# A change to a kernel

A Trainium2 kernel in raw Bass. Each change is traced through the code before it is run; then its result is given, and at the end why.

## The inputs

The reference program's inputs, by name, type and shape:

~~~text
x: float32 [16, 128, 1024]
ctx_4096: float32 [16, 128, 1024]
g_xattn: float32 [1]
g_ffn: float32 [1]
L0_xattn_weight: float32 [128, 128, 3]
L0_ffn_gate_w: float32 [1024, 8]
L0_ffn_up_w: float32 [1024, 2048]
L0_ffn_down_w: float32 [2048, 1024]
L0_ffn_fc1_w: float32 [1024, 512]
L0_ffn_fc2_w: float32 [512, 1024]
L0_ffn_expert_w: float32 [512, 512]
L0_ffn_ln_gamma: float32 [1024]
L0_ffn_ln_beta: float32 [1024]
~~~

## The kernel

This version passes the check below. Parts that the changes do not touch are left out, as marked.

~~~python
from contextlib import ExitStack
import concourse.bass as bass
from concourse import mybir
ALU = mybir.AluOpType
ACT = mybir.ActivationFunctionType
AX = mybir.AxisListType
F32 = mybir.dt.float32
F16 = mybir.dt.float16
BF16 = mybir.dt.bfloat16
I32 = mybir.dt.int32
RMAX = bass.bass_isa.ReduceOp.max
RADD = bass.bass_isa.ReduceOp.add
P = 128
LN_EPS = 1e-5
COS_EPS = 1e-8
LOG_ACT = 10
# ... lines 17 to 21 left out
def flamingo_block(nc, x, ctx, g_xattn, g_ffn, w_xattn, w_gate, w_up, w_down, w_fc1, w_fc2,
                   w_expert, ln_gamma, ln_beta, out):
    B, C, T = x.shape
    INT = w_up.shape[1]
# ... lines 26 to 28 left out
    IT = INT // P
    LT = LAT // P
    BB = 4
    NB = B // BB
    TOK = BB * C
    UT = LT + IT
    HALF = T // 2
    G = 3
    NR = 4
    CH = T // 32
    UIN = 16
    with ExitStack() as es:
        def sb(name, shape, dt):
            return es.enter_context(nc.sbuf_tensor(name, shape, dt))
        def ps(name, shape):
            return es.enter_context(nc.psum_tensor(name, shape, F32))
# ... lines 45 to 51 stand in the diff
        up_raw = big[:, :].rearrange("p (k i) -> p k i", k=KB)
        dn = big[:, :].bitcast(F16).rearrange("p (c s h) -> p c s h", c=IT, s=2)
# ... lines 54 to 56 left out
        w2 = w2_raw[:, :, :].bitcast(F16).rearrange("p l (s h) -> p l s h", s=2)
        gate = sb("gate", [P, KB, 2 * NE], F16)
# ... lines 59 to 71 left out
        gam = lgb[:, LT * TOK:LT * TOK + T]
        bet = lgb[:, LT * TOK + T:]
        ring_f = sb("ring", [P, NR, T], F32)
        ring = ring_f[:, :, :].bitcast(F16).rearrange("p r (s k i) -> p r s k i", s=2, k=KB)
        wx_raw = ring_f[:, 3, 0:G * P]
        gate_raw = ring_f[:, 3, G * P:G * P + KB * NE].rearrange("p (k e) -> p k e", k=KB)
# ... lines 78 to 80 left out
        work = sb("work", [P, 2, T], F32)
        hi_tmp = work[:, 1, :].bitcast(F16).rearrange("p (b h) -> p b h", b=2)
        y = sb("y", [P, T], F32)
# ... lines 84 to 98 stand in the diff
        x_buf = [work[:, 0, :], work[:, 1, :], x_tail[:, 0, :], x_tail[:, 1, :]]
        prod_first = [w2_raw[:, 2, :], w2_raw[:, 3, :]]
# ... lines 101 to 126 left out
        rs = sb("rs", [P, 3, 2], F32)
        LX, L1, LY = range(3)
# ... lines 129 to 131 left out
        rs_x = sb("rs_x", [P, 2, BB], F32)
# ... lines 133 to 146 left out
        e_in, f2_in, f1_in, gb_in = sem("e_in"), sem("f2_in"), sem("f1_in"), sem("gb_in")
        upraw_in = [sem(f"upraw_in{k}") for k in range(KB)]
        dnraw_in = [sem(f"dnraw_in{k}") for k in range(IT)]
        x_in = [sem(f"x_in{k}") for k in range(2)]
# ... lines 151 to 153 left out
        u_in = [sem(f"u_in{k}") for k in range(2)]
        shift_out = sem("shift_out")
        sim_in = [sem(f"sim_in{k}") for k in range(2)]
        fc1_out = [sem(f"fc1_out{k}") for k in range(LT)]
        ring_in = [sem(f"ring_in{k}") for k in range(NR)]
        stg_out = [sem(f"stg_out{k}") for k in range(NR)]
        simrow_out, edge_out = sem("simrow_out"), sem("edge_out")
        out_done = sem("out_done")
# ... lines 162 to 174 left out
        dn_rdy = [sem(f"dn_rdy{k}") for k in range(2)]
        prod1, prod0 = sem("prod1"), sem("prod0")
        prod_used = sem("prod_used")
        part_rdy = sem("part_rdy")
        pads_rdy = sem("pads_rdy")
        sums_done, s0_rdy, nrm_rdy, simo_rdy = sem("sums_done"), sem("s0_rdy"), sem("nrm_rdy"), sem("simo_rdy")
        first_col_rdy, next_col_done = sem("first_col_rdy"), sem("next_col_done")
        var_rdy = [sem(f"var_rdy{k}") for k in range(3)]
        std_rdy = [sem(f"std_rdy{k}") for k in range(3)]
        rs_rdy = [sem(f"rs_rdy{k}") for k in range(3)]
        f_hi, f_rdy = sem("f_hi"), sem("f_rdy")
        p_done, comb, left_sum = sem("p_done"), sem("comb"), sem("left_sum")
        xn_rdy, tr_done, xt_hi, xt_rdy = sem("xn_rdy"), sem("tr_done"), sem("xt_hi"), sem("xt_rdy")
        home_rdy = sem("home_rdy")
        up_done, up_evac = sem("up_done"), sem("up_evac")
        relu_rdy, sq_hid, h_hi, h_rdy = sem("relu_rdy"), sem("sq_hid"), sem("h_hi"), sem("h_rdy")
        l_hi, l_rdy = sem("l_hi"), sem("l_rdy")
        gate_done, rw_rdy = sem("gate_done"), sem("rw_rdy")
# ... lines 193 to 206 stand in the diff
        SCALE_T = 12
        DN_SPLIT = {12: (0, 2), 13: (2, 4), 14: (4, 6), 15: (6, 8), 16: (8, 9), 17: (9, 10), 18: (10, 11),
# ... lines 209 to 218 stand in the diff
            return lgb[:, LT * TOK + (c - IT + 2) * T:LT * TOK + (c - IT + 3) * T]
        block = es.enter_context(nc.Block())
        @block.sync
        def _(sp):
            def ahead(value):
                return value if isinstance(value, int) else sp.snap(sp.to_reg(value))
# ... lines 225 to 230 stand in the diff
                    sp.wait_ge(prod_used, 2 * q)
                sp.dma_start(scr[0], ctx[bass.ds(q, 1)].rearrange("o p t -> p (o t)"))\
                    .then_inc(ctx_in, 16)
            def store_sims(m):
                sp.wait_ge(simo_rdy, m + 1)
                first = BB * T * m
                sp.dma_start(side_dram[bass.ds(first + 2, BB * T)].rearrange("(c t) -> c t", t=32), simo[:, 0, :])\
                    .then_inc(simrow_out, 16)
                sp.dma_start(self_dram[bass.ds(first, BB * T)].rearrange("(c t) -> c t", t=32), simo[:, 1, :])\
                    .then_inc(simrow_out, 16)
            def store_first_sims():
                sp.wait_ge(simo_rdy, 1)
                sp.dma_start(side_dram[2:2 + BB * T].rearrange("(c t) -> c t", t=P), sums_0[:, 1, 0:P])\
# ... lines 244 to 295 stand in the diff
                sp.wait_ge(edge_out, 16)
                if j >= 2:
# ... lines 298 to 300 left out
                    sp.wait_ge(gate_w_rdy, 1)
                sims_into(j, b)
# ... lines 303 to 310 stand in the diff
                        sp.wait_ge(up_done, UT * n + t - NR + 1)
                    if first and t < LT:
                        sp.wait_ge(fc1_out[t], 16)
                    elif first:
# ... lines 315 to 320 stand in the diff
                            load_ctx(m, 0)
                            sp.wait_ge(home_rdy, BB * m - 1)
                            load_x(m, 0, 0)
                            if not first:
# ... lines 325 to 337 stand in the diff
                .then_inc(g_in, 16)
            sp.dma_start(ctx_first[:, 0, :], ctx[0]).then_inc(ctx_first_in[0], 16)
            load_x(0, 0, 0)
            load_x(0, 1, 1)
# ... lines 342 to 357 left out
            for j in range(2, BB):
                first_unfold(j)
                first_sims(j)
                for k in (UP_ORDER[0:3], UP_ORDER[3:8])[j - 2]:
                    if k == KB - 2:
                        sp.wait_ge(fc1_rdy, LT)
                    if k == 0:
# ... lines 365 to 384 stand in the diff
            def products(m, j):
                q = BB * m + j
# ... lines 387 to 394 stand in the diff
                pool.tensor_tensor(scr[0], scr[0], scr[0], ALU.mult).then_inc(prod0, 1)
# ... lines 396 to 411 stand in the diff
                pool.tensor_tensor(home[:, j, :], work[:, j % 2, :], bet, ALU.add).then_inc(home_rdy, 1)
            def dn_lo(c):
# ... lines 414 to 416 left out
                pool.tensor_tensor(dn[:, c, LO, :], dn_raw(c), dn[:, c, HI, :], ALU.subtract)\
                    .then_inc(dn_rdy[1], 1)
# ... lines 419 to 441 left out
            pool.drain().then_inc(pads_rdy, 1)
# ... lines 443 to 450 left out
            for j in range(BB):
                pool.wait_ge(f_hi, j + 1)
                pool.tensor_tensor(fp[j][:, 1, 1:T + 1], scr[j % 2], fp[j][:, 0, 1:T + 1], ALU.subtract)\
                    .then_inc(f_rdy, 1)
# ... lines 455 to 460 left out
            def keep_first(j):
# ... lines 462 to 464 left out
                pool.tensor_scalar(home[:, j, :], x_buf[j], 1.0, 1.0, ALU.mult, ALU.mult)\
                    .then_inc(home_rdy, 1)
# ... lines 467 to 476 left out
            def up_half(n, first=False):
                for j in range(BB):
# ... lines 479 to 481 left out
                            .then_inc(amax_all, 1)
# ... lines 483 to 492 stand in the diff
                    pool.wait_ge(gb_in, 32)
                    pool.tensor_scalar(gam, gam, th[:, 1:2], 1.0, ALU.mult, ALU.mult)
                    pool.tensor_scalar(bet, bet, th[:, 1:2], 1.0, ALU.mult, ALU.mult)
                    pool.drain()
                    for k in range(BB):
                        pool.tensor_tensor(home[:, k, :], home[:, k, :], bet, ALU.add)
            def down_half(n, phase_a):
                for j in range(BB if phase_a else BB - 1):
                    finish(n, j)
                    if phase_a:
                        keep(n + 1, j)
            up_half(0, first=True)
            down_half(0, True)
            with pool.Fori(1, NB - 1) as n:
                up_half(n)
                down_half(n, True)
            down_half(NB - 1, False)
        @block.scalar
        def _(act):
            def std(k, q):
                act.wait_ge(var_rdy[k], q + 1)
                act.activation(sd[:, k, 1:2], sd[:, k, 0:1], ACT.Sqrt).then_inc(std_rdy[k], 1)
# ... lines 515 to 539 stand in the diff
                act.wait_ge(rs_rdy[L1], q + 1)
                act.activation(scr[j % 2 if first else 0], x_buf[j] if first else work[:, j % 2, :],
                               ACT.Identity, bias=rs[:, L1, 1:2], scale=rs[:, L1, 0:1]).then_inc(xn_rdy, 1)
            def xt_his(m, j, h):
                bank = first_turn_bank(j, h) if isinstance(m, int) and m == 0 else psP[:, h, :]
                act.wait_ge(tr_done, 2 * (BB * m + j) + h + 1)
                act.activation(xT[:, 4 * h:4 * h + 4, 0, P * j:P * j + P],
                               bank.rearrange("p (k t) -> p k t", k=4), ACT.Copy).then_inc(xt_hi, 1)
            def finish(n, j):
                q = BB * n + j
                std(LY, q)
# ... lines 551 to 559 stand in the diff
                    act.wait_ge(out_done, 16 * (BB * n + j))
                act.activation(y[:, :], psS[:, :], ACT.Copy, scale=c_s).then_inc(s_evac, 1)
            def up_half(n, phase_a, first=False):
                m = n + 1
                for t in range(UT):
                    if first and t < NR:
                        for it in range(NR * t, NR * t + NR):
# ... lines 567 to 571 left out
                    if first and t == LT + 8:
                        for k in range(NR):
                            act.wait_ge(stg_out[k], 16 * (IT // NR))
                    act.wait_ge(up_done, UT * n + t + 1)
# ... lines 576 to 579 left out
                    else:
                        i = IT * n + t - LT
                        buf = hbuf[:, t % 2, :]
                        if t >= LT + 2:
                            act.wait_ge(h_rdy, i - 1)
                        act.activation(buf, bank, ACT.Relu, scale=2.0 ** HID_SHIFT).then_inc(relu_rdy, 1)
                        act.wait_ge(sq_hid, i + 1)
# ... lines 587 to 594 stand in the diff
                        for l in range(*W2_SPLIT.get(t, (0, 0))):
# ... lines 596 to 611 left out
            def dn_split_hi(c):
                act.wait_ge(scale_rdy, 5)
                if c >= 2:
                    act.wait_ge(dn_rdy[c % 2], c // 2)
                act.activation(dn[:, c, HI, :], dn_raw(c), ACT.Copy, scale=wsc[:, WDN:WDN + 1])\
                    .then_inc(dn_hi, 1)
            def tile_hi(it):
                act.wait_ge(scale_rdy, 3)
                if it >= NR:
                    act.wait_ge(stg_out[it % NR], 16 * (it // NR))
                act.activation(staging[:, it % NR, 0, :, :], up_raw[:, :, P * it:P * it + P], ACT.Copy,
                               scale=wsc[:, WUP:WUP + 1]).then_inc(stg_hi, 1)
            def tile_out(it):
                act.wait_ge(stg_rdy, it + 1)
                act.dma_start(pair_dram[LT + it], staging[:, it % NR].rearrange("p s k i -> p (s k i)"))\
                    .then_inc(stg_out[it % NR], 16)
# ... lines 628 to 652 stand in the diff
                        yh = y[:, HALF * h:HALF * h + HALF]
                        act.activation(yh, yh, ACT.Identity, bias=rs[:, LY, 1:2], scale=rs[:, LY, 0:1])\
                            .then_inc(nrm_half, 1)
                    for h in range(2):
                        act.wait_ge(fin_half, h + 1)
                        act.dma_start(out[B - 1][:, HALF * h:HALF * h + HALF], y[:, HALF * h:HALF * h + HALF])\
                            .then_inc(out_done, 16)
            def up_squares(k):
# ... lines 661 to 664 left out
                elif n == 1:
                    act.wait_ge(u_in[0], UIN)
                act.activation(squares[n % 2], up_raw[:, k, :], ACT.Square).then_inc(sq_rdy, 1)
            def w2_evac(l):
                act.wait_ge(w2_done, l + 1)
                if l == 2:
                    act.wait_ge(part_rdy, 1)
# ... lines 672 to 682 left out
            ctx_squares(0)
# ... lines 684 to 694 stand in the diff
                act.wait_ge(eT_done, k + 1)
                act.activation(ET[:, k, :], up_bank[k], ACT.Copy).then_inc(eT_rdy, 1)
            act.wait_ge(scale_rdy, 1)
            act.wait_ge(wxT_done, 1)
            act.activation(wx[:, :, 0, :], psM[:, 0:G * P].rearrange("p (g o) -> p g o", g=G), ACT.Copy,
                           scale=wsc[:, WX:WX + 1]).then_inc(wx_hi, 1)
            act.activation(gate[:, :, 0:NE], gate_raw, ACT.Copy, scale=wsc[:, WG:WG + 1]).then_inc(gate_hi, 1)
# ... lines 702 to 705 left out
            act.wait_ge(part_rdy, 1)
            for t in range(LT):
                act.activation(fc1_staging[:, t, 0], fc1_raw[:, :, P * t:P * t + P], ACT.Copy,
                               scale=wsc[:, WF1:WF1 + 1]).then_inc(fc1_hi, 1)
# ... lines 710 to 730 left out
            act.wait_ge(tr_done, 2 * BB)
            act.wait_ge(rs_rdy[L1], BB)
            for b in range(2):
                act.wait_ge(u_in[b], 2 * UIN)
            act.wait_ge(home_rdy, BB)
# ... lines 736 to 743 left out
        def _(dve):
            def half_stats(k, src, h):
                dve.bn_stats(st[:, k, h, :], src[:, HALF * h:HALF * h + HALF])
            def stats(k, src, mvk, sdk, halves=(0, 1)):
# ... lines 748 to 752 left out
                dve.tensor_scalar(sdk[:, 0:1], mvk[:, 1:2], LN_EPS, None, ALU.add).then_inc(var_rdy[k], 1)
# ... lines 754 to 767 left out
            def normalise(k, q, src, scale, halves=(0, 1)):
                stats(k, src, mv[:, k, :], sd[:, k, :], halves)
                scale_bias(k, q, scale, mv[:, k, :], sd[:, k, :], rs[:, k, :])
            def sum_products(m, j, which):
                first = isinstance(m, int) and m == 0
                q = BB * m + j
                if which == 1:
                    dve.wait_ge(prod1, q + 1)
                    if j == 0 and not (isinstance(m, int) and m <= 1):
                        dve.wait_ge(out_done, 16 * BB * (m - 1))
                    src = prod_first[j % 2] if first else sides_a[:, 0:T]
                else:
                    dve.wait_ge(prod0, q + 1)
                    src = ctx_first[:, j, :] if first else scr[0]
                dve.transpose(y[:, :], src).then_inc(prod_used, 1)
                dve.drain()
                dve.tensor_reduce(part[:, which, CH * j:CH * j + CH],
                                  y[:, :].rearrange("p (c a) -> p c a", a=32), AX.X, ALU.add)
                if which == 0 and j == BB - 1:
                    dve.drain().then_inc(part_rdy, 1)
                else:
                    dve.drain()
            def cosines(m):
# ... lines 791 to 810 left out
                if not (isinstance(m, int) and m == 0):
                    dve.wait_ge(simrow_out, 32 * m)
# ... lines 813 to 815 left out
            def first_cosines():
# ... lines 817 to 820 left out
                dve.drain().then_inc(part_rdy, 1)
# ... lines 822 to 839 left out
                dve.reciprocal(nt_0[:, :, 0:P], nt_0[:, :, 0:P])
# ... lines 841 to 850 stand in the diff
                    dve.scalar_tensor_tensor(out=fc1_staging[:, t, 1], in0=fc1_raw[:, :, P * t:P * t + P],
                                             scalar=wsc[:, WF1:WF1 + 1], in1=fc1_staging[:, t, 0],
                                             op0=ALU.mult, op1=ALU.subtract).then_inc(fc1_rdy, 1)
            def combine(m, j):
                first = isinstance(m, int) and m == 0
                q = BB * m + j
                xr = x_buf[j] if first else work[:, j % 2, :]
                b = j % 2 if first else 0
                if first:
# ... lines 860 to 865 stand in the diff
                    xh = xr[:, t0:t0 + HALF]
                    left, right = scr[b][:, 0:HALF], scr[b][:, HALF:T]
# ... lines 868 to 886 left out
                    half_stats(L1, xr, h)
                    if first and j == 0 and h == 0:
# ... lines 889 to 896 stand in the diff
                    for h in range(2):
                        dve.bn_stats(st_x[:, j, h, :], x_buf[j][:, HALF * h:HALF * h + HALF])
# ... lines 899 to 904 left out
                dve.drain().then_inc(var_rdy[LX], BB)
                dve.wait_ge(std_rdy[LX], BB)
# ... lines 907 to 919 left out
                dve.drain().then_inc(rs_rdy[LX], BB)
            def xt_los(m, j, halves=(0, 1)):
                for h in halves:
                    bank = first_turn_bank(j, h) if isinstance(m, int) and m == 0 else psP[:, h, :]
                    dve.wait_ge(xt_hi, 2 * (BB * m + j) + h + 1)
                    dst = xT[:, 4 * h:4 * h + 4, :, P * j:P * j + P]
                    dve.tensor_tensor(dst[:, :, 1, :], bank.rearrange("p (k t) -> p k t", k=4),
                                      dst[:, :, 0, :], ALU.subtract).then_inc(xt_rdy, 1)
# ... lines 928 to 936 left out
            def take_r(n, j):
                q = BB * n + j
                dve.wait_ge(r_done, q + 1)
                dve.wait_ge(s_evac, q + 1)
                dve.scalar_tensor_tensor(out=y[:, :], in0=psR[:, :], scalar=rw[:, j:j + 1], in1=y[:, :],
                                         op0=ALU.mult, op1=ALU.add).then_inc(r_evac, 1)
            def y_stats(n, j):
                dve.drain()
                normalise(LY, BB * n + j, y, 1.0)
# ... lines 946 to 964 left out
            def dn_lo(c):
                dve.wait_ge(dn_hi, c + 1)
                dve.scalar_tensor_tensor(out=dn[:, c, LO, :], in0=dn_raw(c), scalar=wsc[:, WDN:WDN + 1],
                                         in1=dn[:, c, HI, :], op0=ALU.mult, op1=ALU.subtract)\
                    .then_inc(dn_rdy[0], 1)
            def tile_lo(it):
                dve.wait_ge(stg_hi, it + 1)
                dve.scalar_tensor_tensor(out=staging[:, it % NR, 1, :, :], in0=up_raw[:, :, P * it:P * it + P],
                                         scalar=wsc[:, WUP:WUP + 1], in1=staging[:, it % NR, 0, :, :],
                                         op0=ALU.mult, op1=ALU.subtract).then_inc(stg_rdy, 1)
# ... lines 975 to 977 left out
            def norm_scale(k, turn):
                dve.wait_ge(amax_all, turn)
                pow2(k, k + 1, amr[:, k:k + 1], 2.0 ** -24, 63.5)
            def up_half(n, phase_a, first=False):
                m = n + 1
                for t in range(UT):
# ... lines 984 to 987 left out
                    if t < LT:
                        dve.wait_ge(l_hi, LT * n + t + 1)
                        dve.scalar_tensor_tensor(out=lat[:, t, 1, :], in0=bank, scalar=2.0 ** LAT_SHIFT,
                                                 in1=lat[:, t, 0, :], op0=ALU.mult, op1=ALU.subtract)\
                            .then_inc(up_evac, 1)
                    else:
                        i = IT * n + t - LT
                        dve.wait_ge(relu_rdy, i + 1)
                        dve.scalar_tensor_tensor(out=hbuf[:, t % 2, :], in0=bank, scalar=0.0,
                                                 in1=hbuf[:, t % 2, :], op0=ALU.max, op1=ALU.mult)
# ... lines 998 to 1013 stand in the diff
                    if first and t == SCALE_T:
# ... lines 1015 to 1025 left out
                                dn_lo(c)
                routing(n)
# ... lines 1028 to 1053 stand in the diff
                for h in range(2):
                    yh = y[:, HALF * h:HALF * h + HALF]
# ... lines 1056 to 1080 left out
            dve.scalar_tensor_tensor(out=wx[:, :, 1, :], in0=psM[:, 0:G * P].rearrange("p (g o) -> p g o", g=G),
                                     scalar=wsc[:, WX:WX + 1], in1=wx[:, :, 0, :], op0=ALU.mult,
                                     op1=ALU.subtract).then_inc(wx_rdy, 1)
# ... lines 1084 to 1117 left out
        def _(pe):
# ... lines 1119 to 1135 left out
            def xattn(m, j, h):
                first = isinstance(m, int) and m == 0
                q = BB * m + j
                b = j % 2 if first else 0
                if h == 1:
                    pe.wait_ge(comb, 2 * q + 1)
                elif first:
                    pe.wait_ge(u_in[b], UIN * (j // 2 + 1))
                    if j == 0:
                        pe.wait_ge(wx_rdy, 1)
                        pe.wait_ge(s0_rdy, 1)
                    if j > 0:
                        pe.wait_ge(comb, 2 * j)
                else:
                    pe.wait_ge(u_in[0], UIN * (q - 1))
                    pe.wait_ge(xt_rdy, 2 * q)
                t0 = HALF * h
                for g in range(G):
                    for n, (w, v) in enumerate(((0, 0), (0, 1), (1, 0))):
                        mm = pe.matmul(psP[:, g, :], wx[:, g, w, :], U[b][:, g, v, t0:t0 + HALF],
                                       start=(n == 0), stop=(n == 2))
                mm.then_inc(p_done, 1)
            def turn(m, j):
                pe.wait_ge(xn_rdy, BB * m + j + 1)
                for h in range(2):
                    for k in range(4):
                        mm = pe.transpose(psP[:, h, P * k:P * k + P],
                                          scr[0][:, P * (4 * h + k):P * (4 * h + k) + P], ident[:, :])
                    mm.then_inc(tr_done, 1)
            def turn_first(j, h):
# ... lines 1166 to 1173 left out
                mm.then_inc(tr_done, 1)
            def up_half(n, phase_a):
                m = n + 1
                pe.wait_ge(xt_rdy, 2 * BB * m)
                for t in range(UT):
                    pe.wait_ge(ring_in[t % NR], 16 * (n * (UT // NR) + t // NR + 1))
                    if t >= NR:
                        pe.wait_ge(up_evac, UT * n + t - NR + 1)
# ... lines 1182 to 1188 left out
                    mm.then_inc(up_done, 1)
# ... lines 1190 to 1203 left out
            def shared(j, i0, i1, first=False):
                for i in range(i0, i1):
                    if first:
                        pe.wait_ge(dn_rdy[i % 2], i // 2 + 1)
                    for a, b in ((0, HI), (0, LO), (1, HI)):
                        for h in range(2):
                            mm = pe.matmul(psS[:, HALF * h:HALF * h + HALF], hT[:, i, a, P * j:P * j + P],
                                           dn[:, i, b, HALF * h:HALF * h + HALF],
                                           start=(i == 0 and a == 0 and b == HI),
                                           stop=(i == IT - 1 and a == 1))
                return mm
# ... lines 1215 to 1223 left out
            def down_half(n, phase_a, first=False):
                m = n + 1
                for j in range(BB):
                    q = BB * n + j
                    if j == 0:
                        pe.wait_ge(up_evac, UT * (n + 1) - 2)
                        pe.wait_ge(h_rdy, IT * (n + 1) - 2)
                        if first:
# ... lines 1232 to 1247 stand in the diff
                        pe.wait_ge(up_evac, UT * (n + 1))
                    if not phase_a and j == BB - 1:
                        for h in range(2):
# ... lines 1251 to 1257 stand in the diff
            for j in range(BB):
                first_sums(j)
            pe.drain().then_inc(sums_done, 1)
            pe.wait_ge(small_in, 32)
            for g in range(G):
# ... lines 1263 to 1318 left out
            up_half(NB - 1, False)
            down_half(NB - 1, False)
_INS = ["x", "ctx_4096", "g_xattn", "g_ffn", "L0_xattn_weight", "L0_ffn_gate_w", "L0_ffn_up_w",
        "L0_ffn_down_w", "L0_ffn_fc1_w", "L0_ffn_fc2_w", "L0_ffn_expert_w", "L0_ffn_ln_gamma",
        "L0_ffn_ln_beta"]
def kernel(**inputs):
# ... lines 1325 to 1331 stand in the diff
        arrays[f"in_{name}"] = a
        args.append(nc.dram_tensor(f"in_{name}", a.shape, mybir.dt.from_np(a.dtype), kind="ExternalInput").ap())
    out = nc.dram_tensor("out_rows", tuple(inputs["x"].shape), F32, kind="ExternalOutput").ap()
# ... lines 1335 to 1337 left out
~~~

## The check

Each version is built for the chip and then run in the instruction-level simulator with its race detector on. The run must end, and the outputs must be finite and agree with the reference within bounds. A version can fail by a data race, a semaphore race, a deadlock, NaN or inf, wrong values, a read of memory that it has not written, or a refusal by the build. The simulator fills memory that was never written with NaN and refuses most reads of bytes that still belong to an earlier tile.

## Change 1, to the kernel above

~~~diff
--- before.py
+++ after.py
@@ -45,7 +45,7 @@
         def sem(name):
             return es.enter_context(nc.semaphore(name))
         pair_dram = nc.dram_tensor("pair_scratch", (UT, P, 2 * KB * P), F16, kind="Internal").ap()
-        shift_dram = nc.dram_tensor("shift_scratch", (2, P, G, 2, T), F16, kind="Internal").ap()
+        shift_dram = nc.dram_tensor("shift_scratch", (BB, P, G, 2, T), F16, kind="Internal").ap()
         side_dram = nc.dram_tensor("side_scratch", (B * T + 2,), F32, kind="Internal").ap()
         self_dram = nc.dram_tensor("self_scratch", (B * T,), F32, kind="Internal").ap()
         big = sb("big", [P, IT * T], F32)
@@ -84,15 +84,17 @@
         scr_a = sb("scr", [P, T], F32)
         sides_a = sb("sides", [P, T + 2], F32)
         side_a = sb("sim_side", [P, T + 2], F32)
+        u_buf = sb("u_buf", [P, G, T], F32)
+        f_pair = sb("f_pair", [P, T + 2], F32)
         squares = [y[:, :].bitcast(BF16), sides_a[:, 0:T].bitcast(BF16)]
         hbuf = side_a[:, 0:1024].rearrange("p (b t) -> p b t", b=2)
         def as_pairs(buf):
             return buf.bitcast(F16).rearrange("p (s t) -> p s t", s=2)
         spare = [hid[:, 2 * T + (T + 2) * k:2 * T + (T + 2) * (k + 1)] for k in range(5)]
         scr = [scr_a[:, :], spare[3][:, 0:T]]
-        fp = [as_pairs(b) for b in (sides_a[:, :], spare[2], spare[0], spare[1])]
-        fp_flat = [b.bitcast(F16) for b in (sides_a[:, :], spare[2], spare[0], spare[1])]
-        U = [ring_f[:, 0:G, :].bitcast(F16).rearrange("p g (s t) -> p g s t", s=2),
+        fp = [as_pairs(b) for b in (f_pair[:, :], spare[2], spare[0], spare[1])]
+        fp_flat = [b.bitcast(F16) for b in (f_pair[:, :], spare[2], spare[0], spare[1])]
+        U = [u_buf[:, :, :].bitcast(F16).rearrange("p g (s t) -> p g s t", s=2),
              lgb[:, 0:G * T].bitcast(F16).rearrange("p (g s t) -> p g s t", g=G, s=2)]
         sim_side = [side_a[:, :], spare[4]]
         sim_self = [ring_f[:, 3, :], bet]
@@ -193,14 +195,12 @@
         s_done, r_done, s_evac, r_evac = sem("s_done"), sem("r_done"), sem("s_evac"), sem("r_evac")
         y_nrm, y_fin = sem("y_nrm"), sem("y_fin")
         r_half, nrm_half, fin_half = sem("r_half"), sem("nrm_half"), sem("fin_half")
-        SIM_T = 2
         UP_ORDER = [2, 3, 4, 5, 6, 7, 0, 1]
         UP_SQ = ((), (), (4, 5), (0, 1))
         UP_SQ_MID = ((), (2, 3), (6, 7), ())
         W2_SQ = ((0, 1, 2), (3,), (), ())
         W2_WITH = ((2,), (3,), (), ())
         SUMS_T = 16
-        LNX_T = 18
         W2_SPLIT = {4: (0, 2), 5: (2, 4)}
         DN_LOAD = {4: (0, 2), 5: (2, 5), 6: (5, 8), 7: (8, 11), 8: (11, 14), 9: (14, 16)}
         DN_SQUARE = {t + 2: c for t, c in DN_LOAD.items()}
@@ -209,10 +209,17 @@
                     19: (11, 12)}
         DN_LATE = range(12, IT)
         SIM_STEP = 3
-        S_CUTS = (9, 12)
-        S_CUTS_0, S_CUTS_00 = (10, 13), (12, 14)
-        def sim_tile(first, j):
-            return NR + SIM_STEP * j if first else SIM_T + 4 * j
+        TURN, FIRST_HALF, SECOND_HALF = range(3)
+        IN_SHARED = ({2: FIRST_HALF, 12: SECOND_HALF}, {3: TURN, 7: FIRST_HALF, 11: SECOND_HALF},
+                     {3: TURN, 7: FIRST_HALF, 11: SECOND_HALF}, {2: TURN, 5: FIRST_HALF, 8: SECOND_HALF})
+        IN_FIRST_SHARED = {10: FIRST_HALF, 14: SECOND_HALF}
+        def sim_tile(j):
+            return NR + SIM_STEP * j
+        def f_tile(j):
+            return sim_tile(j) + 2
+        def x_loads(m, j):
+            per_slot = (BB + 2, 2)[j % 2]
+            return 16 * (1 + per_slot * (m - 1) + (BB if j % 2 == 0 else 0) + j // 2 + 1)
         def dn_raw(c):
             if c < IT - 2:
                 return big[:, (c + 2) * T:(c + 3) * T]
@@ -225,6 +232,10 @@
             def load_x(m, j, slot):
                 sp.dma_start(work[:, slot, :], x[bass.ds(BB * m + j, 1)].rearrange("o p t -> p (o t)"))\
                     .then_inc(x_in[slot], 16)
+            def store_out(n, j):
+                sp.wait_ge(y_fin, ahead(BB * n + j + 1))
+                sp.dma_start(out[bass.ds(BB * n + j, 1)].rearrange("o p t -> p (o t)"), y[:, :])\
+                    .then_inc(out_done, 16)
             def load_ctx(m, j):
                 q = BB * m + j
                 if j > 0:
@@ -244,52 +255,52 @@
                     .then_inc(simrow_out, 16)
                 sp.dma_start(self_dram[0:BB * T].rearrange("(c t) -> c t", t=P), sums_0[:, 0, 0:P])\
                     .then_inc(simrow_out, 16)
-            def shifts_out(j):
+            def shifts_out(slot, buf):
                 for k in range(G):
-                    sp.dma_start(shift_dram[j % 2][:, k], fp[j][:, :, k:k + T]).then_inc(shift_out, 16)
-            def unfold_into(j):
-                rows = shift_dram[j % 2].rearrange("c k s t -> (c k) s t").rearrange("(g p) s t -> p g s t", p=P)
-                sp.dma_start(U[j % 2], rows).then_inc(u_in[j % 2], 16)
+                    sp.dma_start(shift_dram[slot][:, k], fp[buf][:, :, k:k + T]).then_inc(shift_out, 16)
+            def f_out(m, j):
+                sp.wait_ge(f_rdy, ahead(BB * m + j + 1))
+                shifts_out(j, 0)
+                load_x(m, (j + 1) % BB, 0)
+            def unfold_into(slot, b):
+                rows = shift_dram[slot].rearrange("c k s t -> (c k) s t").rearrange("(g p) s t -> p g s t", p=P)
+                sp.dma_start(U[b], rows).then_inc(u_in[b], 16)
             def sims_into(q, b):
                 side = side_dram[bass.ds(q * T + 1, T + 1)].rearrange("(a t) -> a t", a=1)
                 same = self_dram[bass.ds(q * T, T)].rearrange("(a t) -> a t", a=1)
                 sp.dma_start(sim_side[b][:, 0:T + 1], side.broadcast_to([P, T + 1])).then_inc(sim_in[b], 16)
                 sp.dma_start(sim_self[b], same.broadcast_to([P, T])).then_inc(sim_in[b], 16)
+            def first_unfolded(m):
+                sp.wait_ge(shift_out, ahead(16 * G * BB * (m + 1)))
+                unfold_into(0, 0)
+            def first_sims_of(m):
+                sp.wait_ge(simrow_out, ahead(32 * (m + 1)))
+                sp.wait_ge(h_rdy, ahead(IT * m))
+                sp.wait_ge(up_done, ahead(UT * m))
+                sims_into(BB * m, 0)
             def phase_a_loads(m, j):
                 q = BB * m + j
-                f_count, pad_count, shifted = ahead(q + 1), ahead(m + 1), ahead(16 * G * (q + 1))
-                used = ahead(2 * q if j > 0 else UT * m)
-                rows, combined, hidden = ahead(32 * (m + 1)), ahead(q), ahead(IT * m)
-                sp.wait_ge(f_rdy, f_count)
-                sp.wait_ge(pads_rdy, pad_count)
-                shifts_out(0)
-                sp.wait_ge(shift_out, shifted)
-                if j > 0:
-                    sp.wait_ge(p_done, used)
-                else:
-                    sp.wait_ge(up_done, used)
-                unfold_into(0)
-                sp.wait_ge(simrow_out, rows)
-                if j > 0:
-                    sp.wait_ge(var_rdy[L1], combined)
-                else:
-                    sp.wait_ge(h_rdy, hidden)
+                used, combined, kept = ahead(2 * q), ahead(q), ahead(q)
+                sp.wait_ge(p_done, used)
+                unfold_into(j, 0)
+                sp.wait_ge(var_rdy[L1], combined)
                 sims_into(q, 0)
-                if 1 <= j < BB - 1:
-                    sp.wait_ge(home_rdy, BB * m + j)
+                store_out(m - 1, j - 1)
+                if j < BB - 1:
+                    sp.wait_ge(home_rdy, kept)
                     load_x(m, j + 1, (j + 1) % 2)
             def first_unfold(j):
                 sp.wait_ge(f_rdy, j + 1)
                 sp.wait_ge(pads_rdy, 1)
                 if j >= 2:
                     sp.wait_ge(u_in[j % 2], UIN * (j // 2))
-                shifts_out(j)
+                shifts_out(j, j)
                 sp.wait_ge(shift_out, 16 * G * (j + 1))
                 if j >= 2:
                     sp.wait_ge(p_done, 2 * (j - 1))
                 if j == 1:
                     sp.wait_ge(eT_done, LT)
-                unfold_into(j)
+                unfold_into(j, j % 2)
             def first_sims(j):
                 b = j % 2
                 sp.wait_ge(simrow_out, 32)
@@ -303,8 +314,8 @@
             def up_half(n, phase_a, first=False):
                 m = n + 1
                 for t in range(UT):
-                    if t == 0:
-                        sp.wait_ge(p_done, 2 * BB * m)
+                    if t == 0 and not first:
+                        sp.wait_ge(up_done, UT * n)
                     if t == G:
                         sp.wait_ge(rs_rdy[L1], BB * m)
                     if t >= NR:
@@ -315,6 +326,8 @@
                         sp.wait_ge(stg_out[t % NR], 16 * ((t - LT) // NR + 1))
                     sp.dma_start(ring_f[:, t % NR, :].bitcast(F16), pair_dram[t])\
                         .then_inc(ring_in[t % NR], 16)
+                    if t == NR - 1 and not first:
+                        store_out(n - 1, BB - 1)
                     if phase_a:
                         if t == NR - 1:
                             sp.wait_ge(tr_done, 2 * BB * m)
@@ -325,13 +338,34 @@
                                 sp.wait_ge(home_rdy, BB * m)
                                 load_x(m, 1, 1)
                         for j in range(1, BB):
-                            if t == sim_tile(first, j) + (2 if first else 3):
+                            if t == sim_tile(j) + 2:
                                 load_ctx(m, j)
+                        for j in range(BB - 1):
+                            if t == f_tile(j) + 5:
+                                f_out(m, j)
                 if phase_a:
+                    f_out(m, BB - 1)
                     store_sims(m)
                     if first:
                         sp.wait_ge(dn_sq, IT)
                         load_x(m, 1, 1)
+                    first_unfolded(m)
+            def down_half(n, phase_a, first=False):
+                m = n + 1
+                if phase_a:
+                    first_sims_of(m)
+                if first:
+                    for k in range(2):
+                        sp.wait_ge(dn_rdy[k], IT // 2)
+                    sp.dma_start(gam, ln_gamma.rearrange("(a h) -> a h", a=1).broadcast_to([P, T]))\
+                        .then_inc(gb_in, 16)
+                    sp.dma_start(bet, ln_beta.rearrange("(a h) -> a h", a=1).broadcast_to([P, T]))\
+                        .then_inc(gb_in, 16)
+                for j in range(1, BB):
+                    if phase_a:
+                        phase_a_loads(m, j)
+                    else:
+                        store_out(n, j - 1)
             sp.dma_start(g_col[:, 0:1], g_xattn.rearrange("(a b) -> a b", a=1).broadcast_to([P, 1]))\
                 .then_inc(g_in, 16)
             sp.dma_start(g_col[:, 1:2], g_ffn.rearrange("(a b) -> a b", a=1).broadcast_to([P, 1]))\
@@ -365,20 +399,12 @@
                         sp.wait_ge(w2_done, LT)
                     sp.dma_start(up_raw[:, k, :], w_up[k * P:(k + 1) * P, :]).then_inc(upraw_in[k], 16)
             up_half(0, True, first=True)
-            for j in range(BB):
-                phase_a_loads(1, j)
-                if j == 0:
-                    for k in range(2):
-                        sp.wait_ge(dn_rdy[k], IT // 2)
-                    sp.dma_start(gam, ln_gamma.rearrange("(a h) -> a h", a=1).broadcast_to([P, T]))\
-                        .then_inc(gb_in, 16)
-                    sp.dma_start(bet, ln_beta.rearrange("(a h) -> a h", a=1).broadcast_to([P, T]))\
-                        .then_inc(gb_in, 16)
+            down_half(0, True, first=True)
             with sp.Fori(1, NB - 1) as n:
                 up_half(n, True)
-                for j in range(BB):
-                    phase_a_loads(n + 1, j)
+                down_half(n, True)
             up_half(NB - 1, False)
+            down_half(NB - 1, False)
             sp.wait_ge(out_done, 16 * (B + 1))
         @block.gpsimd
         def _(pool):
@@ -387,8 +413,6 @@
                 pool.wait_ge(ctx_in, 16 * (q - BB + 1))
                 if j > 0:
                     pool.wait_ge(prod_used, 2 * q - 1)
-                else:
-                    pool.wait_ge(u_in[0], UIN * (q - 2))
                 pool.tensor_tensor(sides_a[:, 0:T - 1], scr[0][:, 0:T - 1], scr[0][:, 1:T], ALU.mult)
                 pool.memset(sides_a[:, T - 1:T], 0.0)
                 pool.drain().then_inc(prod1, 1)
@@ -396,16 +420,16 @@
             def pad(b):
                 for c0, c1 in ((0, 1), (T + 1, T + 3), (2 * T + 3, 2 * T + 4)):
                     pool.tensor_tensor(fp_flat[b][:, c0:c1], zeros[:, 0:c1 - c0], zeros[:, 0:c1 - c0], ALU.add)
-            def pads(m):
-                pool.wait_ge(part_rdy, m + 1)
-                pad(0)
-                pool.drain().then_inc(pads_rdy, 1)
             def finish(n, j):
                 pool.wait_ge(y_nrm, BB * n + j + 1)
                 pool.tensor_tensor(y[:, :], y[:, :], gam, ALU.mult)
                 pool.drain()
                 pool.tensor_tensor(y[:, :], y[:, :], home[:, j, :], ALU.add)
                 pool.drain().then_inc(y_fin, 1)
+            def f_lo(m, j):
+                pool.wait_ge(f_hi, BB * m + j + 1)
+                pool.tensor_tensor(fp[0][:, 1, 1:T + 1], work[:, 0, :], fp[0][:, 0, 1:T + 1], ALU.subtract)\
+                    .then_inc(f_rdy, 1)
             def keep(m, j):
                 pool.wait_ge(rs_rdy[L1], BB * m + j + 1)
                 pool.wait_ge(xn_rdy, BB * m + j + 1)
@@ -483,10 +507,12 @@
                     products(n + 1, j)
                     if first and j == 0:
                         move_w2()
+                    if j > 0:
+                        f_lo(n + 1, j - 1)
                 if first:
                     for c in range(1, 4, 2):
                         dn_lo(c)
-                pads(n + 1)
+                f_lo(n + 1, BB - 1)
                 if first:
                     for c in range(5, IT, 2):
                         dn_lo(c)
@@ -515,25 +541,22 @@
             def norms(m):
                 act.wait_ge(s0_rdy, m + 1)
                 act.activation(nrm[:, 0:33], sums[:, 0:33], ACT.Sqrt).then_inc(nrm_rdy, 1)
+            def first_f_pairs(j):
+                b = j % 2
+                act.wait_ge(rs_rdy[LX], j + 1)
+                act.wait_ge(pads_rdy, 1)
+                if j >= 2:
+                    act.wait_ge(f_rdy, j - 1)
+                act.activation(scr[b], x_buf[j], ACT.Identity, bias=rs_x[:, 1, j:j + 1], scale=rs_x[:, 0, j:j + 1])
+                act.drain()
+                act.activation(fp[j][:, 0, 1:T + 1], scr[b], ACT.Copy).then_inc(f_hi, 1)
             def f_pairs(m, j):
-                first = isinstance(m, int) and m == 0
                 q = BB * m + j
-                b = j % 2 if first else 0
                 act.wait_ge(rs_rdy[LX], q + 1)
-                if first:
-                    act.wait_ge(pads_rdy, 1)
-                    if j >= 2:
-                        act.wait_ge(f_rdy, j - 1)
-                else:
-                    act.wait_ge(part_rdy, m + 1)
-                    if j > 0:
-                        act.wait_ge(tr_done, 2 * q)
-                        act.wait_ge(u_in[0], UIN * (q - 2))
-                act.activation(scr[b], x_buf[j] if first else work[:, j % 2, :], ACT.Identity,
-                               bias=rs[:, LX, 1:2] if not first else rs_x[:, 1, j:j + 1],
-                               scale=rs[:, LX, 0:1] if not first else rs_x[:, 0, j:j + 1])
+                act.wait_ge(shift_out, 16 * G * q)
+                act.activation(work[:, 0, :], work[:, 0, :], ACT.Identity, bias=rs[:, LX, 1:2], scale=rs[:, LX, 0:1])
                 act.drain()
-                act.activation(fp[j if first else 0][:, 0, 1:T + 1], scr[b], ACT.Copy).then_inc(f_hi, 1)
+                act.activation(fp[0][:, 0, 1:T + 1], work[:, 0, :], ACT.Copy).then_inc(f_hi, 1)
             def x1_normal(m, j):
                 first = isinstance(m, int) and m == 0
                 q = BB * m + j
@@ -551,9 +574,6 @@
                 act.wait_ge(rs_rdy[LY], q + 1)
                 act.activation(y[:, :], y[:, :], ACT.Identity, bias=rs[:, LY, 1:2],
                                scale=rs[:, LY, 0:1]).then_inc(y_nrm, 1)
-                act.wait_ge(y_fin, q + 1)
-                act.dma_start(out[bass.ds(q, 1)].rearrange("o p t -> p (o t)"), y[:, :])\
-                    .then_inc(out_done, 16)
             def take_s(n, j, phase_a):
                 act.wait_ge(s_done, BB * n + j + 1)
                 if not (isinstance(n, int) and BB * n + j == 0):
@@ -587,8 +607,11 @@
                         act.activation(hT[:, t - LT, 0, :], buf, ACT.Copy).then_inc(h_hi, 1)
                     if phase_a and t == SUMS_T + 1:
                         norms(m)
-                    if phase_a and t == LNX_T:
-                        std(LX, BB * m)
+                    for j in range(BB if phase_a else 0):
+                        if t == f_tile(j):
+                            std(LX, BB * m + j)
+                        if t == f_tile(j) + 1:
+                            f_pairs(m, j)
                     if first:
                         for c in range(*DN_LOAD.get(t, (0, 0))):
                             act.dma_start(dn_raw(c), w_down[P * c:P * c + P, :]).then_inc(dnraw_in[c], 16)
@@ -628,25 +651,22 @@
             def down_half(n, phase_a, first=False):
                 m = n + 1
                 for j in range(BB):
-                    if phase_a:
-                        f_pairs(m, j)
                     if first and j == 0:
                         for c in DN_LATE:
                             dn_split_hi(c)
-                    if j > 0:
-                        finish(n, j - 1)
                     if phase_a:
                         std(L1, BB * m + j)
                         x1_normal(m, j)
-                        if j < BB - 1:
-                            std(LX, BB * m + j + 1)
                     take_s(n, j, phase_a)
-                    if phase_a:
+                    if phase_a and j == BB - 1:
                         for h in range(2):
                             xt_his(m, j, h)
-                if phase_a:
-                    finish(n, BB - 1)
-                else:
+                    if phase_a or j < BB - 1:
+                        finish(n, j)
+                    if phase_a and j < BB - 1:
+                        for h in range(2):
+                            xt_his(m, j, h)
+                if not phase_a:
                     std(LY, B - 1)
                     act.wait_ge(rs_rdy[LY], B)
                     for h in range(2):
@@ -684,11 +704,11 @@
             act.wait_ge(var_rdy[LX], BB)
             act.activation(sd_x[:, 1, :], sd_x[:, 0, :], ACT.Sqrt).then_inc(std_rdy[LX], BB)
             ctx_squares(1)
-            f_pairs(0, 0)
+            first_f_pairs(0)
             ctx_squares(2)
             ctx_squares(3)
             for j in range(1, BB):
-                f_pairs(0, j)
+                first_f_pairs(j)
             act.wait_ge(s0_rdy, 1)
             act.activation(nrm_0[:, 0:P + 1], sums_0[:, 0, 0:P + 1], ACT.Sqrt).then_inc(nrm_rdy, 1)
             for k in range(LT):
@@ -841,10 +861,6 @@
                 dve.drain()
                 dve.tensor_tensor(sums_0[:, :, 0:P], sums_0[:, :, 0:P], nt_0[:, :, 0:P], ALU.mult)
                 dve.drain().then_inc(simo_rdy, 1)
-            def f_los(m, j):
-                dve.wait_ge(f_hi, BB * m + j + 1)
-                dve.tensor_tensor(fp[0][:, 1, 1:T + 1], scr[0], fp[0][:, 0, 1:T + 1], ALU.subtract)\
-                    .then_inc(f_rdy, 1)
             def fc1_los():
                 for t in range(LT):
                     dve.wait_ge(fc1_hi, t + 1)
@@ -860,6 +876,9 @@
                     dve.wait_ge(sim_in[b], 32 * (j // 2 + 1))
                 else:
                     dve.wait_ge(sim_in[0], 32 * (q - 1))
+                    dve.wait_ge(x_in[j % 2], x_loads(m, j))
+                    if j > 0:
+                        dve.wait_ge(tr_done, 2 * q)
                 for h in range(2):
                     t0 = HALF * h
                     dve.wait_ge(p_done, 2 * q + h + 1)
@@ -889,8 +908,10 @@
                         fc1_los()
                 normalise(L1, q, xr, 2.0 ** LOG_ACT, ())
             def x_stats(m, j):
-                dve.wait_ge(x_in[j % 2], (2 * m + j // 2) * 16)
-                normalise(LX, BB * m + j, work[:, j % 2, :], 2.0 ** LOG_ACT)
+                dve.wait_ge(x_in[0], 16 * (1 + (BB + 2) * (m - 1) + j + 1))
+                if j > 0:
+                    dve.wait_ge(f_hi, BB * m + j)
+                normalise(LX, BB * m + j, work[:, 0, :], 2.0 ** LOG_ACT)
             def x_stats_first():
                 for j in range(BB):
                     dve.wait_ge(x_in[j] if j < 2 else x_tail_in[j - 2], 16)
@@ -998,16 +1019,17 @@
                         dve.drain().then_inc(up_evac, 1)
                         dve.drain().then_inc(sq_hid, 1)
                     for j in range(BB if phase_a else 0):
-                        if t in (sim_tile(first, j), sim_tile(first, j) + 1):
-                            sum_products(m, j, 1 if t == sim_tile(first, j) else 0)
+                        if t in (sim_tile(j), sim_tile(j) + 1):
+                            sum_products(m, j, 1 if t == sim_tile(j) else 0)
                     if t >= LT:
                         dve.wait_ge(h_hi, i + 1)
                         dve.tensor_tensor(hT[:, t - LT, 1, :], hbuf[:, t % 2, :], hT[:, t - LT, 0, :],
                                           ALU.subtract).then_inc(h_rdy, 1)
                     if phase_a and t == SUMS_T + 1:
                         cosines(m)
-                    if phase_a and t == LNX_T:
-                        x_stats(m, 0)
+                    for j in range(BB if phase_a else 0):
+                        if t == f_tile(j):
+                            x_stats(m, j)
                     if first and t == SCALE_T - 1:
                         dve.wait_ge(dn_sq, IT)
                         norm_sum(WDN, LT, LT + IT)
@@ -1028,26 +1050,21 @@
             def down_half(n, phase_a, first=False):
                 m = n + 1
                 for j in range(BB):
-                    if phase_a:
-                        f_los(m, j)
                     if first and j == 0:
                         for c in DN_LATE:
                             if c % 2 == 0:
                                 dn_lo(c)
-                    if j > 0:
-                        y_stats(n, j - 1)
                     if phase_a:
                         combine(m, j)
-                        if j < BB - 1:
-                            x_stats(m, j + 1)
-                    if phase_a:
+                    if phase_a and j == BB - 1:
                         xt_los(m, j)
-                    if phase_a or j < BB - 1:
-                        take_r(n, j)
-                    else:
+                    if not phase_a and j == BB - 1:
                         last_rows()
-                if phase_a:
-                    y_stats(n, BB - 1)
+                        continue
+                    take_r(n, j)
+                    y_stats(n, j)
+                    if phase_a and j < BB - 1:
+                        xt_los(m, j)
             def last_rows():
                 j = BB - 1
                 dve.wait_ge(s_evac, B)
@@ -1232,16 +1249,21 @@
                             pe.wait_ge(w2_rdy, LT)
                     else:
                         pe.wait_ge(s_evac, q)
-                    cuts = S_CUTS if j > 0 else (S_CUTS_00 if first else S_CUTS_0)
-                    shared(j, 0, cuts[0], first and j == 0)
-                    if phase_a:
-                        xattn(m, j, 0)
-                    shared(j, *cuts, first and j == 0)
-                    if phase_a:
-                        xattn(m, j, 1)
+                    done = 0
+                    inside = IN_FIRST_SHARED if first and j == 0 else IN_SHARED[j]
+                    for cut in sorted(inside) if phase_a else ():
+                        shared(j, done, cut, first and j == 0)
+                        done = cut
+                        if inside[cut] == TURN:
+                            turn(m, j - 1)
+                        else:
+                            xattn(m, j, 0 if inside[cut] == FIRST_HALF else 1)
+                    if j == 0 and done < IT - 2:
+                        shared(j, done, IT - 2, first)
+                        done = IT - 2
                     if j == 0:
                         pe.wait_ge(h_rdy, IT * (n + 1))
-                    shared(j, cuts[1], IT, first and j == 0).then_inc(s_done, 1)
+                    shared(j, done, IT, first and j == 0).then_inc(s_done, 1)
                     if j > 0:
                         pe.wait_ge(r_evac, q)
                     else:
@@ -1251,7 +1273,7 @@
                             routed(j, 0, LT, (h,)).then_inc(r_half, 1)
                         continue
                     routed(j, 0, LT - 1)
-                    if phase_a:
+                    if phase_a and j == BB - 1:
                         turn(m, j)
                     routed(j, LT - 1, LT).then_inc(r_done, 1)
             pe.wait_ge(const_rdy, 1)
@@ -1325,7 +1347,7 @@
     import numpy as np
     import concourse.bacc as bacc
     from concourse.bass_utils import run_bass_kernel_spmd as run
-    nc = bacc.Bacc("TRN2", target_bir_lowering=False, num_devices=1)
+    nc = bacc.Bacc("TRN2", target_bir_lowering=False, num_devices=1, dynamic_dma_scratch_size=1024)
     arrays, args = {}, []
     for name in _INS:
         a = np.ascontiguousarray(inputs[name])
~~~

### Trace

1. The diff in order.
   - `shift_dram` grows from 2 to BB slots.
   - New `u_buf` (12288 B per partition) and `f_pair` (4104 B) replace ring slots 0..2 and `sides_a` as U[0] and fp[0].
   - `SIM_T`, `LNX_T` and the cuts give way to `IN_SHARED`, `sim_tile`, `f_tile` and `x_loads`.
   - SP gains `store_out`, `f_out`, `first_unfolded`, `first_sims_of` and `down_half`, using `y_fin`, `f_rdy`, `x_in[0]`, `shift_out` and `out_done`.
   - Pool drops a wait on `u_in` and `pads(m)`, and gains `f_lo` in `up_half`.
   - ACT moves `f_pairs` into `up_half`, working in `work[:, 0, :]`, and reorders `down_half`.
   - DVE moves `x_stats` into `up_half`, adds waits in `combine`, and reorders `down_half`.
   - PE places `turn` and `xattn` inside `shared`.
   - `dynamic_dma_scratch_size=1024` is passed to the builder.

2. Constants. `hbuf` splits 1024 columns into two of TOK = 512, so C = 128. `psS` halves of 512 give T = 1024 and KB = 8. `W2_SPLIT` ends at 4, so LT = 4. `DN_LOAD` ends at 16, so IT = 16. Hence UT = 20 and NR = 4. Space grows by 16392 B. If the scratch was the 16 KiB per partition the Trainium skill gives (SBUF), 15360 B come back, a net of about 1 KiB. The total cannot be formed from the printed lines.

3. Do the `x_in` counts agree? Turn 0 puts one load in each slot. Turn m adds to slot 0: x0, then x1, x2, x3 and x0 again from the four `f_out` calls, then x2 from `phase_a_loads`. That is 6 = BB + 2. `x_loads(1, 0)` = 16·6 and `x_loads(1, 2)` = 16·7, which match. Slot 1 gets x1 and x3: `x_loads(1, 1)` = 32 and `x_loads(1, 3)` = 48 match. `x_stats(1, j)` wants 16·(2 + j), also right.

4. Is `work[:, 0, :]` safe under reload? `x_stats` reads it, then ACT rewrites it after `rs_rdy[LX]`. Pool reads it after `f_hi` and raises `f_rdy`, and `f_out` waits for `f_rdy` before `load_x`. Each user is chained to the next. On f_pair, `act.wait_ge(shift_out, 16 * G * q)` asks 192 at q = 4, which is turn 0's 4·3·16. Closed.

5. Removed SP wait `p_done, 2 * BB * m`: does `first_unfolded` overwrite `u_buf` under a reader? SP passes `sp.wait_ge(rs_rdy[L1], BB * m)` at t = G, and that follows `combine`, which follows `p_done`. `shift_out` is asked for 384 at m = 1, which is 8·48. The same `rs_rdy` wait precedes the rewrite of `shift_dram` slots. Closed.

6. Removed `u_in` wait in `products`: `sides_a` no longer holds f pairs. Its earlier DVE reads come before `load_ctx(m, 0)`, which waits on `tr_done`, and `ctx_in` carries that to Pool. Closed.

7. y and its stores. Row 3 of turn n-1 is stored at SP t = 3, before DVE's `sum_products` at t = 4 asks for `out_done` 64·n. The last count is 16·(B-1) + 32 = 16·(B+1), matching the final wait.

8. PE in `down_half`, j = 1: `turn(m, 0)` at cut 3, then `xattn(m, 1, 0)` at 7 waits `xt_rdy` 2q. DVE reaches `xt_los(m, 0)` after `y_stats(n, 0)`. That needs `r_done` of j = 0, which PE issued earlier. No cycle.

9. `up_half` for m = 1. `sim_tile` = 4, 7, 10, 13 and `f_tile` = 6, 9, 12, 15. DVE's `x_stats(1, 1)` at t = 9 needs SP's `f_out(1, 0)` at t = 11. SP there has waited only for tile 7, which needs evacuation of tile 3, so it is reachable. `load_ctx(1, 3)` at SP t = 15 needs DVE's t = 11, also reachable.

10. Pool in the first `up_half` has further work in its queue. Its order of `products`, `f_lo` and `dn_lo` calls is: products(1,0), products(1,1), f_lo(1,0), products(1,2), f_lo(1,1), products(1,3), f_lo(1,2), `dn_lo(1)`, `dn_lo(3)`, `f_lo(1, 3)`, then `for c in range(5, IT, 2): dn_lo(c)`. The old call in the place of `f_lo(1, 3)` was `pads`, which waited for `part_rdy`. Under the old `sim_tile(True, 3)` = 13, DVE gave that at t = 14.

11. Who supplies `f_lo(1, 3)`? It runs `pool.wait_ge(f_hi, BB * m + j + 1)`, that is f_hi ≥ 8. The eighth increment is ACT's `f_pairs(1, 3)`, run at `t == f_tile(j) + 1` = 16. So Pool cannot reach `dn_lo(5)` before ACT is in t = 16.

12. Does ACT need `dn_lo(5)` before t = 16? `DN_SPLIT` gives `15: (6, 8)`. `dn_split_hi(7)` runs `act.wait_ge(dn_rdy[c % 2], c // 2)`, that is dn_rdy[1] ≥ 3. The only increments of `dn_rdy[1]` are Pool's `dn_lo` of odd c, so the third is `dn_lo(5)`.

13. Could ACT handle c = 7 later than t = 15? The loop using `DN_SPLIT` on ACT lies in left-out lines. The table's last entry is `19: (11, 12)`, t stops at 19, and `DN_LATE` starts at 12 in `down_half`. A delay by one tile would leave chunk 11 unsplit, so ACT reads the table at t itself or earlier.

14. Earlier chunks: `dn_split_hi(3)` at t = 13 needs `dn_lo(1)`, behind `f_lo(1, 2)`, whose f_hi comes from `f_pairs(1, 2)` at t = 13. That call stands ahead of the `if first:` part of the same tile, so it passes. `dn_split_hi(5)` at t = 14 needs `dn_lo(3)`, which also passes. At t = 15, ACT waits for Pool's `dn_lo(5)`, Pool waits for f_hi 8, and f_hi 8 stands behind ACT's own wait. The Trainium skill states that the ScalarE and GpSimd queues are strict FIFO (TensorE), so nothing overtakes.

15. Weighing. Counts and buffer reuse in steps 3 to 8 close. The cycle in steps 10 to 14 involves only ACT and Pool program order, so it holds on every schedule in the first pass. The forecast is that the run stops there, with ACT at chunk 7 and Pool in `f_lo(1, 3)`; the only reservation is the unprinted ACT loop.

Verdict before the run: it deadlocks (chance of passing: 8 in 100).

### Result

The version deadlocked.

~~~text
DeadlockException: Deadlock detected!
simulate(): machine quiescent with 44 timeline(s) still parked — deadlock:
  core 0 I-1376: parked on SemWait { wait: SyncWait { sync_type: semaphore, id: 188, ant_name: Some("dn_rdy1"), wait_mode: sem_ge_imm, wait_value: Some(3), wait_reg: None }, receive_overhead_ns: 8 }
  core 0 I-218: parked on SemWait { wait: SyncWait { sync_type: semaphore, id: 210, ant_name: Some("f_rdy"), wait_mode: sem_ge_imm, wait_value: Some(8), wait_reg: None }, receive_overhead_ns: 0 }
  core 0 I-2482: parked on SemWait { wait: SyncWait { sync_type: semaphore, id: 221, ant_name: Some("relu_rdy"), wait_mode: sem_ge_imm, wait_value: Some(13), wait_reg: None }, receive_overhead_ns: 7 }
  core 0 I-4517: parked on SemWait { wait: SyncWait { sync_type: semaphore, id: 197, ant_name: Some("simo_rdy"), wait_mode: sem_ge_imm, wait_value: Some(2), wait_reg: None }, receive_overhead_ns: 29 }
[cut]
~~~

## Trying a fix

Steps 11 to 14 found this: `dn_rdy1` ≥ 3 is ACT's wait for chunk 7, and `f_rdy` ≥ 8 is SP's in `f_out(1, 3)`. Pool's `f_hi` wait lies beyond the cut. Pool must issue `dn_lo(5)` before `f_lo(1, 3)`; `dn_lo(7)` may follow, since `f_pairs(1, 3)` precedes chunk 9.

~~~diff
--- before.py
+++ after.py
@@ -511,9 +511,9 @@
                         f_lo(n + 1, j - 1)
                 if first:
-                    for c in range(1, 4, 2):
+                    for c in range(1, 6, 2):
                         dn_lo(c)
                 f_lo(n + 1, BB - 1)
                 if first:
-                    for c in range(5, IT, 2):
+                    for c in range(7, IT, 2):
                         dn_lo(c)
                     pool.wait_ge(gb_in, 32)
~~~

ACT at tile 15 gets its third `dn_rdy[1]` from `dn_lo(5)`, whose high half comes at tile 14. At tile 16 `f_pairs(1, 3)` frees Pool, and `dn_lo(7)` serves chunk 9 at tile 17. Each odd chunk is still split once, in order, and no count or space changes. The remaining risk is a fault in the reordered `down_half` or a buffer race that the deadlock hid; the printed waits there appear to close. Chance of passing: 83 in 100.

The patched version passed the check.

The pass confirms the order `dn_lo(5)` before `f_lo(1, 3)` in the simulator; the patched version was not run on a chip. The patch cures the fault and keeps the whole change. Pool's `f_hi` wait is inferred from the program order in steps 10 and 11, since the printed part of the message does not show it. Running `f_pairs(1, 3)` by tile 15, ahead of that tile's chunks, would be another place to mend, untested.

## Why change 1 failed

An in-order queue must not put a wait for another engine's later tile ahead of an increment that this other engine needs, directly or through a third engine, before it can reach that tile. Before the change, `pads` stood in that place and waited only for `part_rdy`, which DVE gives at t = 14, so Pool was free again in time.

The cycle is in the code's program order. With the strict FIFO queues the Trainium skill's TensorE page states, a chip would hang too (not run).

The trace in hindsight. The forecast was right, and steps 10 to 12 decided it.

Step 9 is false in "SP there has waited only for tile 7". By its t = 11, SP has also run `load_ctx(1, 1)` at t = 9, with `prod_used` 10 from DVE's tiles 4 and 5, and `f_out(1, 0)` waits for `f_rdy` 5 before loading. The end still holds, since neither needs DVE's tile 9.

Steps 13 and 14 rested on the left-out ACT loop over `DN_SPLIT`. The parked `dn_rdy1` at 3 and `relu_rdy` at 13 settle that chunk 7 is split before tile 16's Relu. The patched version passed, so nothing else in the change failed the check.

To carry over. When a call on an in-order queue is replaced by one that waits for a later tile of another engine, list the increments queued behind it and check whether that engine needs any of them, directly or through a third engine, before that tile.
